# A change to a kernel

A Trainium2 kernel in raw Bass. Each change is traced through the code before it is run; then its result is given, and at the end why.

## The inputs

The reference program's inputs, by name, type and shape:

~~~text
x: float32 [16, 512, 512]
cond_2048: float32 [16, 1024]
mask_BxS_ik0: int32 [16, 512]
mask_BxSx1_fk1: float32 [16, 512, 1]
L0_cond_norm_scale: float32 [512]
L0_cond_norm_bias: float32 [512]
L0_cond_Wq: float32 [512, 512]
L0_cond_bq: float32 [512]
L0_cond_Wk: float32 [512, 512]
L0_cond_bk: float32 [512]
L0_cond_Wv: float32 [512, 512]
L0_cond_bv: float32 [512]
L0_cond_film_emb_W: float32 [1024, 1024]
L0_cond_film_emb_b: float32 [1024]
L0_cond_film_norm_scale: float32 [512]
L0_cond_film_norm_bias: float32 [512]
L0_cond_film_out_W: float32 [512, 512]
L0_cond_film_out_b: float32 [512]
L1_cond_ln_w: float32 [512]
L1_cond_ln_b: float32 [512]
L1_cond_Wq: float32 [512, 512]
L1_cond_bq: float32 [512]
L1_cond_Wk: float32 [512, 512]
L1_cond_bk: float32 [512]
L1_cond_Wv: float32 [512, 512]
L1_cond_bv: float32 [512]
L1_cond_W_emb: float32 [1024, 1024]
L1_cond_b_emb: float32 [1024]
L1_cond_ln2_w: float32 [512]
L1_cond_ln2_b: float32 [512]
L1_cond_W_out: float32 [512, 512]
L1_cond_b_out: float32 [512]
~~~

## The kernel

This version passes the check below. Parts that the changes do not touch are left out, as marked.

~~~python
from contextlib import ExitStack
import concourse.bass as bass
from concourse import mybir
F32, F16, BF16, I32 = mybir.dt.float32, mybir.dt.float16, mybir.dt.bfloat16, mybir.dt.int32
ALU = mybir.AluOpType
ACT = mybir.ActivationFunctionType
AX = mybir.AxisListType
P = 128
B, T, D, E = 16, 512, 512, 1024
NT, NC, NE = T // P, D // P, E // P
HEADS = (16, 8)
EPS = 1e-5
# ... lines 13 to 17 left out
SHIFT = 0.5
WK, WQ, WV, WO = range(4)
HI, LO = 0, 1
G, LNB = 0, 4
NV = 8
# ... lines 23 to 25 left out
YBANK = (6, 7, 5, 3)
FILM, VAL = 4, 5
SPREADS = ((0, WK), (0, WQ), (0, WV), (0, WO), (0, FILM), (1, FILM), (1, WK), (1, WQ), (1, WV), (1, WO))
PROJ, TR, SPARE, TAIL = 0, 3, 4, 5
BIAS_BANK, FILM_BANK = ((5, 6, 7), (SPARE,) * 3), ((5, 6), (SPARE,) * 2)
def build(nc, x, cond, mask0, mask1, w, vec, out):
    with ExitStack() as ctx:
        def sb(name, shape, dt):
            return ctx.enter_context(nc.sbuf_tensor(name, shape, dt))
        def sem(name):
            return ctx.enter_context(nc.semaphore(name))
        wsp = [sb(f"wsp{L}", [P, 4, 2, NC, D], F16) for L in range(2)]
        xin = [sb(f"xin{L}", [P, NT, D], F32) for L in range(2)]
        xr = [sb(f"xr{L}", [P, NT, D], F32) for L in range(2)]
        xh = sb("xh", [P, NT, D], F32)
# ... lines 41 to 43 left out
        qf = sb("qf", [P, 3, D], F32)
        khl = sb("khl", [P, 2, 2, T], F16)
# ... lines 46 to 55 left out
        madd = sb("madd", [P, T], F32)
        bo = sb("bo", [P, D], F32)
# ... lines 58 to 62 left out
        cols = sb("cols", [P, 2 * NV], F32)
        tab = [sb(f"tab{L}", [P, B, NT], F32) for L in range(2)]
        vms = sb("vms", [P, NT], F32)
# ... lines 66 to 72 stand in the diff
        rk = sb("rk", [P, NC], F32)
        nqmax = sb("nqmax", [P, NT, 16], F32)
        rq = sb("rq", [P, NT, 16], F32)
# ... lines 76 to 79 left out
        xnb = sb("xnb", [P, 2, NT], F32)
# ... lines 81 to 85 left out
        ps = ctx.enter_context(nc.psum_tensor("ps", [P, 8, 512], F32))
# ... lines 87 to 90 left out
        AM, AR, S, INV = 0, 6, 12, 18
        CK, CQ, CV, CO, EPSY, CM = 24, 25, 26, 27, 28, 29
        TMP = 30
        def raw(m, L=1):
            return wsp[L][:, m].rearrange("p a k n -> p (a k n)").bitcast(F32).rearrange("p (k n) -> p k n", k=NC)
# ... lines 96 to 98 left out
        weights = ((raw(0), raw(1), raw(2), raw(3)), (raw(1), raw(2), raw(3), raw(WK, 0)))
        qrow = qT[:, :, :, :].rearrange("p a k n -> p (a k n)").bitcast(F32).rearrange("p (k n) -> p k n", k=NC)
        brow = ([qrow[0:1, m, :] for m in range(3)], [raw(0)[0:1, m + 1, :] for m in range(3)])
        nvec = (af[:, :], raw(0)[:, 0, :])
# ... lines 103 to 108 stand in the diff
            return quarters[L][q].rearrange("p t n -> p (t n)").rearrange("p (k n) -> p k n", k=NE)
        s_x, s_rows, s_bc, s_small, s_mask = sem("s_x"), sem("s_rows"), sem("s_bc"), sem("s_small"), sem("s_mask")
# ... lines 111 to 117 stand in the diff
        pe_bias, pe_film, act_abs, act_whi, act_wsc, dve_wlo, pool_wlo, dve_film = (
            sem(n) for n in ("pe_bias", "pe_film", "act_abs", "act_whi", "act_wsc", "dve_wlo", "pool_wlo", "dve_film"))
        dve_spread, pe_max, dve_biasq = sem("dve_spread"), sem("pe_max"), sem("dve_biasq")
        dve_scale, dve_bias = sem("dve_scale"), sem("dve_bias")
        dve_shift = sem("dve_shift")
        dve_keys, dve_emb, dve_fread = (sem(n) for n in ("dve_keys", "dve_emb", "dve_fread"))
        dve_prep = sem("dve_prep")
        pe_k, pe_q, pe_v = (sem(f"pe_{n}") for n in ("k", "q", "v"))
        pe_at, pe_y, pe_o = (sem(f"pe_{n}") for n in ("at", "y", "o"))
        act_xn, act_xhi, act_ke, act_khi, act_qe, act_qhi, act_vhi = (sem(f"act_{n}") for n in ("xn", "xhi", "ke", "khi", "qe", "qhi", "vhi"))
        act_ahi, act_th, act_hhi = (sem(f"act_{n}") for n in ("ahi", "th", "hhi"))
        dve_xst, dve_xag, dve_xvar = (sem(f"dve_{n}") for n in ("xst", "xag", "xvar"))
        dve_kmax, dve_knan, dve_ksum, dve_klo, dve_kb, dve_kb1 = (sem(f"dve_{n}") for n in ("kmax", "knan", "ksum", "klo", "kb", "kb1"))
        dve_q, dve_qmax, dve_qs, dve_rq = (sem(f"dve_{n}") for n in ("q", "qmax", "qs", "rq"))
        dve_vlo, dve_af, dve_alo = (sem(f"dve_{n}") for n in ("vlo", "af", "alo"))
        dve_yst, dve_yag, dve_fa, dve_fb = (sem(f"dve_{n}") for n in ("yst", "yag", "fa", "fb"))
        dve_h, dve_o = sem("dve_h"), sem("dve_o")
        pool_vm, pool_qn, pool_qlo, pool_xr, pool_xstd, pool_xmu, pool_xnb, pool_xlo, pool_yvar, pool_ystd, pool_madd, pool_hlo = (
            sem(f"pool_{n}") for n in ("vm", "qn", "qlo", "xr", "xstd", "xmu", "xnb", "xlo", "yvar", "ystd", "madd", "hlo"))
        def c1(L, j):
            return sc[L][:, j:j + 1]
# ... lines 139 to 155 left out
        def reused(u, n):
            return not (isinstance(u, int) and u < n)
# ... lines 158 to 160 left out
        @block.sync
        def _(sp):
            for L in range(2):
# ... lines 164 to 176 stand in the diff
                sp.wait_ge(s_rows, 16 * 4)
                sp.wait_ge(pool_xlo, n0)
# ... lines 179 to 185 stand in the diff
                sp.wait_ge(s_rows, 16 * 4)
                sp.wait_ge(dve_klo, n0)
                if c == 0 and reused(u, 1):
                    sp.wait_ge(pe_at, n1)
                sp.dma_start_transpose(Ks[:, :, :, P * c:P * c + P].rearrange("p a t n -> p (a t) n"),
                                       khl[:, c % 2].rearrange("p a n -> p (a n)")).then_inc(s_kt[c], 16)
# ... lines 192 to 251 left out
            def load_film(q):
                if q == 3:
                    sp.wait_ge(pe_film, 1)
                sp.dma_start(quarter(0, q), w[0][4].rearrange("(k p) n -> p k n", p=P)[:, :, 256 * q:256 * q + 256]).then_inc(s_film[0][q], 16)
            def moves(u, side, A, Bu, N, N2):
# ... lines 257 to 280 left out
                if Bu is None:
                    store_film_rows(0)
                load_film_rows(u, *A)
                if Bu:
# ... lines 285 to 295 stand in the diff
            def plain_step(u):
                moves(u, u % 2, unit(u), unit(u - 1) if u else None, unit(u + 1) if u < 2 * B - 1 else None,
                      unit(u + 2) if u < 2 * B - 2 else None)
# ... lines 299 to 323 left out
        def _(pool):
            def tt(o, a, b, op):
                return nc.gpsimd.tensor_tensor(o, a, b, op)
# ... lines 327 to 345 left out
            def weight_lo(L, m):
                pool.wait_ge(act_wsc, 1 if L == 0 else m + 2)
                for k in range(NC):
                    low = tt(wsp[L][:, m, LO, k, :], wraw(L, m)[:, k, :], wsp[L][:, m, HI, k, :], ALU.subtract)
                low.then_inc(pool_wlo, 1)
            def mask_add(u, L):
                n = count(pool, 16 * (u + 1))
                pool.wait_ge(pool_const, 4)
                pool.wait_ge(s_mask, n)
                if L == 0:
                    pool.tensor_scalar(madd[:, :], madd[:, :].bitcast(I32), 1.0, MASKED, ALU.is_equal, ALU.mult).then_inc(pool_madd, 1)
                else:
                    pool.wait_ge(dve_keys, 2)
                    pool.tensor_scalar(madd[:, :], madd[:, :], 1.0, c1(1, CM), ALU.subtract, ALU.mult).then_inc(pool_madd, 1)
            def x_std(u):
# ... lines 361 to 363 left out
                tt(xr_std[:, :], xvar[:, :], mhalf[:, :], ALU.pow).then_inc(pool_xstd, 1)
                pool.wait_ge(pool_xstd, u + 1)
                tt(xnb[:, 0, :], xmv[:, :, 0], xr_std[:, :], ALU.mult).then_inc(pool_xmu, 1)
                n = count(pool, u + 1)
                pool.wait_ge(s_rows, 16 * 4)
                pool.wait_ge(pool_xmu, n)
# ... lines 370 to 376 stand in the diff
                    pool.wait_ge(pool_const, 4)
                    pool.wait_ge(s_store[t], n)
                tt(xr[side][:, t, :], xin[side][:, t, :], bo[:, :], ALU.add).then_inc(pool_xr, 1)
            def step(u, side, A, Bu, N, extra={}):
                v = u - 1
                def also(name):
                    if name in extra:
                        extra[name]()
                def query_norm(t):
                    pool.wait_ge(dve_rq, 4 * u + t + 1)
                    pool.wait_ge(act_qe, 4 * u + t + 1)
                    tt(heads(qf[:, t % 3, :], A[0]), heads(qf[:, t % 3, :], A[0]), per_head(rq[:, t], A[0]), ALU.mult).then_inc(pool_qn, 1)
                def query_lo(t):
                    pool.wait_ge(act_qhi, 4 * u + t + 1)
                    tt(qhl[:, t % 2, LO, :], qf[:, t % 3, :], qhl[:, t % 2, HI, :], ALU.subtract).then_inc(pool_qlo, 1)
# ... lines 392 to 394 left out
                def y_std(t):
                    pool.wait_ge(dve_yag, 4 * v + t + 1)
                    tt(yvar[:, t:t + 1], ymv[:, t, 1:2], c1(Bu[0], EPSY), ALU.add).then_inc(pool_yvar, 1)
                    pool.wait_ge(pool_yvar, 4 * v + t + 1)
                    tt(yr_std[:, t:t + 1], yvar[:, t:t + 1], mhalf[:, 0:1], ALU.pow).then_inc(pool_ystd, 1)
                if A:
                    pool.wait_ge(s_x, 16 * (u + 1))
                    if A[0] == 1:
                        pool.wait_ge(s_bo, 16 * 2)
                    elif Bu is None:
                        pool.wait_ge(s_bo, 16)
                    elif not reused(u, 2):
                        pool.wait_ge(pe_film, 3)
                    for t in range(NT):
# ... lines 409 to 414 stand in the diff
                    if N:
# ... lines 416 to 426 stand in the diff
                if A:
                    query_norm(0)
                    query_lo(0)
                if Bu:
# ... lines 431 to 437 left out
                if A:
                    query_norm(2)
                    query_lo(2)
                    query_norm(3)
                    query_lo(3)
# ... lines 443 to 457 stand in the diff
            for u in range(30, 33):
                plain_step(u)
# ... lines 460 to 472 stand in the diff
                if L == 1:
                    if m == WK:
                        act.wait_ge(pe_bias, 6)
                        act.wait_ge(s_fst, 16 * 2)
                    else:
# ... lines 478 to 483 stand in the diff
                        last = nc.scalar.activation(wraw(L, m)[:, k, :], wraw(L, m)[:, k, :], ACT.Copy, scale=gs[:, m, k:k + 1])
                    last.then_inc(act_wsc, 1)
# ... lines 486 to 502 stand in the diff
                def key_exp(c):
                    act.wait_ge(dve_kmax, 4 * u + c + 1)
                    nc.scalar.activation(kf[:, c, :], kf[:, c, :], ACT.Exp, bias=nkmax[:, c:c + 1], scale=-1.0,
                                         accum_out=ksum[:, c:c + 1]).then_inc(act_ke, 1)
                def query_exp(t):
                    act.wait_ge(dve_q, 4 * u + t + 1)
                    nc.scalar.activation(qf[:, t % 3, :], qf[:, t % 3, :], ACT.Exp, scale=c1(A[0], CQ)).then_inc(act_qe, 1)
# ... lines 510 to 523 left out
                def k_hi(c):
                    act.wait_ge(dve_ksum, u + 1)
                    if c >= 2:
                        act.wait_ge(s_kt[c - 2], 16 * u + 16)
                    elif reused(u, 1):
                        act.wait_ge(s_kt[c + 2], 16 * u)
                    nc.scalar.activation(khl[:, c % 2, HI, :], kf[:, c, :], ACT.Copy, scale=rk[:, c:c + 1]).then_inc(act_khi, 1)
# ... lines 531 to 537 left out
                def q_hi(t):
# ... lines 539 to 543 left out
                    nc.scalar.activation(qhl[:, t % 2, HI, :], qf[:, t % 3, :], ACT.Copy).then_inc(act_qhi, 1)
                def x_next(t):
                    x_norm(u + 1, 1 - side, t)
                    x_hi(u + 1, t)
                def also(name):
                    if name in extra:
# ... lines 550 to 574 stand in the diff
                    v_hi(1)
                    k_hi(3)
# ... lines 577 to 583 stand in the diff
                act.wait_ge(dve_af, v + 1)
                if reused(u, 2):
                    act.wait_ge(pe_y, 4 * v)
                nc.scalar.activation(As[:, HI, :], af[:, :], ACT.Copy).then_inc(act_ahi, 1)
# ... lines 588 to 623 left out
                if A:
# ... lines 625 to 630 left out
                    k_hi(3)
                also("end")
            def load_weight(L, m):
# ... lines 634 to 641 stand in the diff
            for t in range(NT):
# ... lines 643 to 648 stand in the diff
                load_film(q)
            def film_late():
                act.wait_ge(pe_film, 5)
                load_film(3)
            def second_weight(m):
                act.wait_ge(pe_film, 8)
                load_weight(1, m)
            def last_weight():
                act.wait_ge(pe_k, 4 * B)
# ... lines 658 to 666 stand in the diff
                      15: {"key1": lambda: split_weight(1, WV), "end": last_weight}, 16: {"end": lambda: split_weight(1, WO)}}
            for u in range(18):
                plain_step(u, extras.get(u, {}))
# ... lines 670 to 675 left out
        def _(dve):
            ts, stt, tt = nc.vector.tensor_scalar, nc.vector.scalar_tensor_tensor, nc.vector.tensor_tensor
            steps = [0]
            def link(ins):
# ... lines 680 to 687 stand in the diff
                n = SPREADS.index((L, j))
                dve.wait_ge(pe_max, n + 1)
                link(nc.vector.reduce_max(c1(L, AR + j), ps[:, SPARE, 0:P], AX.X))
            def power(L, src, j, scale=SHIFT * D):
# ... lines 692 to 696 left out
            def weight_shift(L, m):
                dve.wait_ge(pe_bias, 3 * L + m + 1)
                for k in range(NC):
                    g = cols[:, NV * L + G + k:NV * L + G + k + 1]
# ... lines 701 to 718 stand in the diff
                    if m == WO:
                        dve.wait_ge(act_wsc, 1)
                    else:
                        dve.wait_ge(dve_wlo, m + 1)
# ... lines 723 to 730 stand in the diff
            def key_constants(L):
                link(ts(c1(L, CM), c1(L, S + WK), XS, 1.0e6, ALU.mult, ALU.mult))
                ts(c1(L, CK), c1(L, INV + WK), -1.0 / XS, None, ALU.mult).then_inc(dve_keys, 1)
            def query_constants(L):
                ts(c1(L, CQ), c1(L, INV + WQ), 1.0 / XS, None, ALU.mult).then_inc(dve_biasq, 1)
                dve.wait_ge(dve_biasq, L + 1)
            def value_constants(L):
                link(ts(c1(L, CV), c1(L, INV + WV), 1.0 / XS, None, ALU.mult))
                power(L, c1(L, AR + WV), VAL, (1.0 + SHIFT) * D * SHIFT * D)
                link(ts(c1(L, TMP + 2), c1(L, S + VAL), PS, None, ALU.mult))
                link(tt(c1(L, TMP + 2), c1(L, TMP + 2), c1(L, TMP + 2), ALU.mult))
                link(ts(c1(L, EPSY), c1(L, TMP + 2), EPS, None, ALU.mult))
                link(ts(tab[L][:, :, 0:NT], tab[L][:, :, 0:NT], c1(L, S + VAL), c1(L, CV), ALU.mult, ALU.mult))
                nc.vector.tensor_copy(c1(L, TMP + 3), c1(L, EPSY)).then_inc(dve_prep, 1)
            def film_read(L, half):
# ... lines 746 to 749 left out
                source = ps[0:B, FILM_BANK[L][half], :]
                if half == 0:
# ... lines 752 to 768 stand in the diff
                power(L, c1(L, AR + FILM), FILM)
                ts(film_rows[L], film_rows[L], sc[L][0:B, S + FILM:S + FILM + 1], 0.5, ALU.mult, ALU.mult).then_inc(dve_film, 1)
            def output_constant(L):
                link(tt(c1(L, CO), c1(L, INV + WO), c1(L, INV + FILM), ALU.mult))
            def x_stats(w, side, t):
                if t == 0:
                    dve.wait_ge(s_x, 16 * (w + 1))
                nc.vector.bn_stats(xbs[:, t, :], xin[side][:, t, :]).then_inc(dve_xst, 1)
# ... lines 777 to 786 left out
            def all_masked(u, b):
                dve.wait_ge(pool_madd, u + 1)
                nc.vector.reduce_max(nan0[:, 0:1], madd[:, :], AX.X).then_inc(dve_kb1, 1)
                dve.wait_ge(dve_kb1, b + 1)
                ts(nan0[:, 1:2], nan0[:, 0:1], 10.0, 0.0, ALU.mult, ALU.mult).then_inc(dve_kb, 1)
            def step(u, side, A, Bu, N, extra={}):
                v = u - 1
                order = MIXED if Bu else PLAIN
                def key_max(c):
                    n, masked = (count(dve, m) for m in (4 * u + c + 1, u + 1))
                    dve.wait_ge(s_rows, 16 * 4)
                    dve.wait_ge(pe_k, n)
                    if c == 0:
                        dve.wait_ge(pool_madd, masked)
                    nc.vector.tensor_tensor_reduce(out=kf[:, c, :], in0=ps[:, bank(order, "k", c), :], in1=madd[:, :], scale=c1(A[0], CK), scalar=FAR,
                                                   op0=ALU.add, op1=ALU.min, accum_out=nkmax[:, c:c + 1]).then_inc(dve_kmax, 1)
# ... lines 803 to 825 left out
                def key_sum():
                    n = count(dve, u + 1)
                    dve.wait_ge(act_ke, 4 * u + 4)
                    ts(ksum[:, :], ksum[:, :], 1.0 / PS, nan0[:, 1:2] if A[0] == 0 else 0.0, ALU.mult, ALU.add).then_inc(dve_knan, 1)
                    dve.wait_ge(s_rows, 16 * 4)
                    dve.wait_ge(dve_knan, n)
                    nc.vector.reciprocal(rk[:, :], ksum[:, :]).then_inc(dve_ksum, 1)
# ... lines 833 to 864 left out
                def v_lo(t):
                    dve.wait_ge(act_vhi, 4 * u + t + 1)
                    stt(Vs[:, LO, t, :], ps[:, bank(order, "v", t), :], vms[:, t:t + 1], Vs[:, HI, t, :], ALU.mult, ALU.subtract).then_inc(dve_vlo, 1)
                def k_lo(c):
                    dve.wait_ge(act_khi, 4 * u + c + 1)
                    stt(khl[:, c % 2, LO, :], kf[:, c, :], rk[:, c:c + 1], khl[:, c % 2, HI, :], ALU.mult, ALU.subtract).then_inc(dve_klo, 1)
                def output(t):
# ... lines 872 to 874 left out
                    stt(xr[1 - side][:, t, :], ps[:, YBANK[t], :], c1(Bu[0], CO), xr[1 - side][:, t, :], ALU.mult, ALU.add).then_inc(dve_o, 1)
                def also(name):
# ... lines 877 to 918 stand in the diff
                    x_stats(u + 1, 1 - side, 0)
                    x_stats(u + 1, 1 - side, 1)
# ... lines 921 to 928 left out
                stt(af[:, :].rearrange("p (c n) -> p c n", n=P), ps[:, TAIL, :].rearrange("p (c n) -> p c n", n=P), 1.0 / PS,
                    diag[Bu[0]][:, :].rearrange("p (c n) -> p c n", c=1).to_broadcast((P, NC, P)), ALU.mult, ALU.mult).then_inc(dve_af, 1)
# ... lines 931 to 995 left out
            def condition():
# ... lines 997 to 1001 left out
                ts(vtmp[0:B, 0, :], vtmp[0:B, 0, :], 1.0, None, ALU.add).then_inc(dve_emb, 1)
# ... lines 1003 to 1011 left out
                dve.wait_ge(dve_emb, 2)
            columns()
# ... lines 1014 to 1050 stand in the diff
            def second_norm():
                dve.wait_ge(s_fst, 16 * 2)
                norm_vectors(1)
# ... lines 1054 to 1059 left out
            def scale_value():
                weight_scale(1, WV)
                value_constants(1)
            def scale_output():
                weight_scale(1, WO)
# ... lines 1065 to 1074 stand in the diff
                      14: {"start": lambda: weight_bound(1, WV), "key1": scale_value},
                      16: {"key1": lambda: weight_bound(1, WO), "late": scale_output}}
            for u in range(18):
# ... lines 1078 to 1081 left out
            for u in range(30, 33):
                plain_step(u)
        @block.tensor
        def _(pe):
# ... lines 1086 to 1092 stand in the diff
                        pe.wait_ge(dve_film, 2)
                    else:
                        pe.wait_ge(dve_shift, 3 + m)
# ... lines 1096 to 1098 left out
                mm(into, part[0:1, :], brow[L][m], start=False, stop=True).then_inc(pe_bias, 1)
            def column_max(L, j):
                pe.wait_ge(dve_spread, SPREADS.index((L, j)) + 1)
                if L == 1 and j == WK:
                    pe.wait_ge(dve_shift, 6)
                elif L == 1 and j < FILM:
                    pe.wait_ge(dve_scale, 4 + j)
                mm(ps[:, SPARE, 0:P], part[:, :], spread[:, :], start=True, stop=True).then_inc(pe_max, 1)
            def film(L, half):
# ... lines 1108 to 1112 left out
                for q in (2 * half, 2 * half + 1):
                    pe.wait_ge(s_film[L][q], 16)
                    for k in range(NE):
                        last = mm(ps[0:B, FILM_BANK[L][half], 256 * (q % 2):256 * (q % 2) + 256], embT[:, k, :], quarter(L, q)[:, k, :],
                                  start=(k == 0), stop=(k == NE - 1))
                    last.then_inc(pe_film, 1)
            def step(u, side, A, Bu, N, extra={}):
# ... lines 1120 to 1153 left out
                def queries(t):
                    free("q", t)
                    if t == 0:
                        wait_split(pe, A[0], WQ)
                    W = wsp[A[0]][:, WQ]
                    product(bank(order, "q", t), lambda a, k: xT[side][:, a, k, P * t:P * t + P], lambda b, k: W[:, b, k, :]).then_inc(pe_q, 1)
# ... lines 1160 to 1165 left out
                def attention():
# ... lines 1167 to 1174 left out
                    for c in range(NC):
                        n = 0
                        for a, b in PRODUCTS:
                            for t in range(NT):
                                last = mm(ps[:, TAIL, P * c:P * c + P], st[:, a, t, P * c:P * c + P], mv[:, b, t, P * c:P * c + P],
# ... lines 1180 to 1182 left out
                def ys(t):
# ... lines 1184 to 1192 left out
                    for c in range(NC):
                        for n, (a, b) in enumerate(PRODUCTS):
                            last = mm(ps[:, YBANK[t], P * c:P * c + P], qT[:, a, c, P * t:P * t + P], As[:, b, P * c:P * c + P],
                                      start=(n == 0), stop=(n == 2))
                    last.then_inc(pe_y, 1)
                def output(t):
                    pe.wait_ge(s_ht[t], 16 * (v + 1))
                    if t == 0:
                        wait_split(pe, Bu[0], WO)
                    pe.wait_ge(dve_fa, 4 * v + t + 1)
                    W = wsp[Bu[0]][:, WO]
                    product(YBANK[t], lambda a, k: hT[:, a, k, P * t:P * t + P], lambda b, k: W[:, b, k, :]).then_inc(pe_o, 1)
                def also(name):
                    if name in extra:
# ... lines 1207 to 1226 stand in the diff
                attention()
                if A:
                    keys(1)
# ... lines 1230 to 1247 left out
                    output(t)
            pe.wait_ge(pool_const, 6)
# ... lines 1250 to 1255 stand in the diff
                nc.tensor.transpose(ps[:, TR, B * k:B * k + B], gb[0:B, k // 4, P * (k % 4):P * (k % 4) + P], ident[0:B, 0:B])
            for L in range(2):
                for t in range(NT):
# ... lines 1259 to 1274 stand in the diff
            for u in range(18):
                plain_step(u, extras.get(u, {}))
# ... lines 1277 to 1283 left out
_VEC = [dict(g="norm_scale", lnb="norm_bias", fs="film_norm_scale", fb="film_norm_bias", bk="bk", be="film_emb_b", bq="bq", bv="bv",
             bo="film_out_b"),
        dict(g="ln_w", lnb="ln_b", fs="ln2_w", fb="ln2_b", bk="bk", be="b_emb", bq="bq", bv="bv", bo="b_out")]
def kernel(**inputs):
# ... lines 1288 to 1300 left out
    mask0, mask1 = dram("mask_BxS_ik0"), dram("mask_BxSx1_fk1", (B, T))
    w = [[dram(n) for n in names] for names in _W]
    vec = [{k: dram(f"L{L}_cond_{n}") for k, n in names.items()} for L, names in enumerate(_VEC)]
# ... lines 1304 to 1307 left out
~~~

## The check

Each version is built for the chip and then run in the instruction-level simulator with its race detector on. The run must end, and the outputs must be finite and agree with the reference within bounds. A version can fail by a data race, a semaphore race, a deadlock, NaN or inf, wrong values, a read of memory that it has not written, or a refusal by the build. The simulator fills memory that was never written with NaN and refuses most reads of bytes that still belong to an earlier tile.

## Change 1, to the kernel above

~~~diff
--- before.py
+++ after.py
@@ -66,7 +66,7 @@
         sc = [sb(f"sc{L}", [P, 40], F32) for L in range(2)]
         gs = sb("gs", [P, 4, NC], F32)
         gabs = sb("gabs", [P, NC], F32)
-        kam = sb("kam", [P, 2, NC], F32)
+        kam = sb("kam", [P, 4, NC], F32)
         nan0 = sb("nan0", [P, 2], F32)
         nkmax = sb("nkmax", [P, NC], F32)
         ksum = sb("ksum", [P, NC], F32)
@@ -103,6 +103,10 @@
         frow = ([th[0:B, 0, :], th[0:B, 1, :], gb[0:B, 0, :], gb[0:B, 1, :]], [raw(0)[0:B, i, :] for i in range(4)])
         film_rows = (th[0:B, :, :].rearrange("p a n -> p (a n)"), raw(0)[0:B, 0:2, :].rearrange("p a n -> p (a n)"))
         xhl = [xh[:, 2 + i, :].bitcast(F16).rearrange("p (a n) -> p a n", a=2) for i in range(2)]
+        def x_full(w, t):
+            return qf[:, t - 2, :] if t >= 2 and not reused(w, 1) else xh[:, t % 2, :]
+        def x_parts(w, t):
+            return khl[:, t - 2] if t >= 2 and not reused(w, 1) else xhl[t % 2]
         def wraw(L, m):
             return weights[L][m]
         def quarter(L, q):
@@ -111,7 +115,7 @@
         s_w = [[sem(f"s_w{L}_{m}") for m in range(4)] for L in range(2)]
         s_film = [[sem(f"s_film{L}_{q}") for q in range(4)] for L in range(2)]
         s_store = [sem(f"s_store{t}") for t in range(NT)]
-        s_bc1, s_bo = sem("s_bc1"), sem("s_bo")
+        s_bck, s_bc1, s_bo, act_part = sem("s_bck"), sem("s_bc1"), sem("s_bo"), sem("act_part")
         s_frow, s_fst, s_gb = sem("s_frow"), sem("s_fst"), sem("s_gb")
         s_xt, s_kt, s_qt, s_ht = ([sem(f"s_{n}{t}") for t in range(NT)] for n in ("xt", "kt", "qt", "ht"))
         pool_const, dve_pro, act_pro, pe_pro = sem("pool_const"), sem("dve_pro"), sem("act_pro"), sem("pe_pro")
@@ -164,13 +168,16 @@
                 for j, name in ((G, "g"), (LNB, "lnb")):
                     r = NV * L + j
                     sp.dma_start(rows[r:r + 4, :], vec[L][name].rearrange("(r p) -> r p", p=P)).then_inc(s_rows, 16)
+            sp.dma_start(brow[0][WK], vec[0]["bk"].rearrange("(a n) -> a n", a=1)).then_inc(s_bck, 16)
             sp.dma_start(xin[0][:, :, :], x_rows[0]).then_inc(s_x, 16)
+            sp.dma_start(madd[:, :].bitcast(I32), mask0[0:1, :].to_broadcast((P, T))).then_inc(s_mask, 16)
             sp.dma_start(gb[0:B, :, :].rearrange("p a n -> p (a n)"), cond).then_inc(s_small, 16)
             sp.dma_start(vtmp[0:B, 0, :].bitcast(I32), mask0).then_inc(s_small, 16)
             sp.dma_start(vtmp[0:B, 1, :], mask1).then_inc(s_small, 16)
-            for m, name in enumerate(("bk", "bq", "bv")):
+            for m, name in ((WQ, "bq"), (WV, "bv")):
                 sp.dma_start(brow[0][m], vec[0][name].rearrange("(a n) -> a n", a=1)).then_inc(s_bc, 16)
-            sp.dma_start(madd[:, :].bitcast(I32), mask0[0:1, :].to_broadcast((P, T))).then_inc(s_mask, 16)
+            for m in (WQ, WV):
+                sp.dma_start(raw(m), w[0][m].rearrange("(k p) n -> p k n", p=P)).then_inc(s_w[0][m], 16)
             def x_move(w, t, side):
                 n0 = count(sp, 4 * w + t + 1)
                 n1 = count(sp, 4 * w - 7 + t)
@@ -179,7 +186,7 @@
                 if reused(w, 2):
                     sp.wait_ge(pe_v, n1)
                 sp.dma_start_transpose(xT[side][:, :, :, P * t:P * t + P].rearrange("p a k n -> p (a k) n"),
-                                       xhl[t % 2].rearrange("p a n -> p (a n)")).then_inc(s_xt[t], 16)
+                                       x_parts(w, t).rearrange("p a n -> p (a n)")).then_inc(s_xt[t], 16)
             def key_move(u, c):
                 n0 = count(sp, 4 * u + c + 1)
                 n1 = count(sp, u)
@@ -285,11 +292,12 @@
                     store(v, 1 - side, *Bu)
             for t in range(NT):
                 x_move(0, t, 0)
+            load_film(0)
+            load_film(1)
             sp.dma_start(xin[1][:, :, :], x_rows[1]).then_inc(s_x, 16)
-            for q in range(3):
-                load_film(q)
+            sp.dma_start(bo[:, :], vec[0]["bo"].rearrange("(a n) -> a n", a=1).to_broadcast((P, D))).then_inc(s_bo, 16)
+            load_film(2)
             sp.dma_start(raw(WO), w[0][WO].rearrange("(k p) n -> p k n", p=P)).then_inc(s_w[0][WO], 16)
-            sp.dma_start(bo[:, :], vec[0]["bo"].rearrange("(a n) -> a n", a=1).to_broadcast((P, D))).then_inc(s_bo, 16)
             sp.wait_ge(pe_pro, 2)
             film_vectors(0)
             load_film(3)
@@ -370,7 +378,7 @@
                 pool.tensor_scalar(xnb[:, 1, :], xnb[:, 0, :], -1.0, SHIFT * XS, ALU.mult, ALU.add).then_inc(pool_xnb, 1)
             def x_lo(w, t):
                 pool.wait_ge(act_xhi, 4 * w + t + 1)
-                tt(xhl[t % 2][:, LO, :], xh[:, t % 2, :], xhl[t % 2][:, HI, :], ALU.subtract).then_inc(pool_xlo, 1)
+                tt(x_parts(w, t)[:, LO, :], x_full(w, t), x_parts(w, t)[:, HI, :], ALU.subtract).then_inc(pool_xlo, 1)
             def residual(u, side, t):
                 if reused(u, 2):
                     n = count(pool, 16 * (u - 1))
@@ -409,6 +417,24 @@
                         residual(u, side, t)
                 if N:
                     x_std(u + 1)
+                if Bu is None:
+                    x_lo(1, 0)
+                    x_lo(1, 1)
+                    pool.wait_ge(dve_prep, 1)
+                    pool.tensor_copy(vms[:, :], tab[0][:, 0, 0:4]).then_inc(pool_vm, 1)
+                    query_norm(0)
+                    x_lo(1, 2)
+                    query_lo(0)
+                    query_norm(1)
+                    x_lo(1, 3)
+                    query_lo(1)
+                    query_norm(2)
+                    also("query2")
+                    query_lo(2)
+                    query_norm(3)
+                    query_lo(3)
+                    mask_add(1, 0)
+                    return
                 if Bu:
                     y_std(0)
                 for t in range(NT):
@@ -416,11 +442,10 @@
                         x_lo(u + 1, t)
                     if Bu and t < 3:
                         y_std(t + 1)
-                if A:
+                if A and Bu:
                     pool.wait_ge(dve_prep, A[0] + 1)
-                    if Bu:
-                        pool.wait_ge(act_vhi, 4 * u)
-                        pool.wait_ge(dve_vlo, 4 * u)
+                    pool.wait_ge(act_vhi, 4 * u)
+                    pool.wait_ge(dve_vlo, 4 * u)
                     pool.tensor_copy(vms[:, :], tab[A[0]][:, bass.ds(A[1], 1), 0:4].rearrange("p a c -> p (a c)")).then_inc(pool_vm, 1)
                 if Bu:
                     h_lo(0)
@@ -443,15 +468,15 @@
                     if N:
                         mask_add(u + 1, N[0])
                 also("end")
+            mask_add(0, 0)
             x_std(0)
             for t in range(NT):
                 x_lo(0, t)
-            mask_add(0, 0)
             def plain_step(u, extra={}):
                 step(u, u % 2, unit(u) if u < 2 * B else None, unit(u - 1) if u else None, unit(u + 1) if u < 2 * B - 1 else None, extra)
             lows = {0: (0, WO), 13: (1, WK), 14: (1, WQ), 15: (1, WV), 16: (1, WO)}
             for u in range(18):
-                plain_step(u, {"end": lambda: weight_lo(*lows[u])} if u in lows else {})
+                plain_step(u, {"end" if u else "query2": lambda: weight_lo(*lows[u])} if u in lows else {})
             with pool.Fori(9, 15) as i:
                 step(2 * i, 0, (1, 2 * i - 16), (1, 2 * i - 17), (1, 2 * i - 15))
                 step(2 * i + 1, 1, (1, 2 * i - 15), (1, 2 * i - 16), (1, 2 * i - 14))
@@ -460,13 +485,9 @@
         @block.scalar
         def _(act):
             def weight_abs(m):
-                if m < WO:
-                    act.wait_ge(dve_shift, m + 1)
-                else:
-                    act.wait_ge(s_w[0][m], 16)
-                act.wait_ge(dve_spread, 1 if m == WQ else 3)
+                act.wait_ge(s_w[0][m], 16)
                 for k in range(NC):
-                    last = nc.scalar.activation(wsp[0][:, m, LO, k, :], wraw(0, m)[:, k, :], ACT.Abs, accum_out=kam[:, 1, k:k + 1])
+                    last = nc.scalar.activation(wsp[0][:, m, LO, k, :], wraw(0, m)[:, k, :], ACT.Abs, accum_out=kam[:, m, k:k + 1])
                 last.then_inc(act_abs, 1)
             def split_weight(L, m):
                 act.wait_ge(dve_scale, 4 * L + m + 1)
@@ -478,6 +499,8 @@
                         act.wait_ge(pool_wlo, m + 1)
                 for k in range(NC):
                     last = nc.scalar.activation(wsp[L][:, m, HI, k, :], wraw(L, m)[:, k, :], ACT.Copy, scale=gs[:, m, k:k + 1])
+                    if L == 0 and m < WO and k < NC - 1:
+                        last.then_inc(act_part, 1)
                 last.then_inc(act_whi, 1)
                 if L == 1 or m == WO:
                     for k in range(NC):
@@ -486,17 +509,15 @@
             def x_norm(w, side, t):
                 if t == 0:
                     act.wait_ge(pool_xnb, w + 1)
-                if t >= 2 or reused(w, 1):
+                if reused(w, 1):
                     act.wait_ge(pool_xlo, 4 * w + t - 1)
-                nc.scalar.activation(xh[:, t % 2, :], xin[side][:, t, :], ACT.Identity, bias=xnb[:, 1, t:t + 1],
+                nc.scalar.activation(x_full(w, t), xin[side][:, t, :], ACT.Identity, bias=xnb[:, 1, t:t + 1],
                                      scale=xr_std[:, t:t + 1]).then_inc(act_xn, 1)
             def x_hi(w, t):
-                if t >= 2:
-                    act.wait_ge(s_xt[t - 2], 16 * w + 16)
-                elif reused(w, 1):
-                    act.wait_ge(s_xt[t + 2], 16 * w)
+                if reused(w, 1):
+                    act.wait_ge(s_xt[(t + 2) % NT], 16 * w + 16 * (t // 2))
                 act.wait_ge(act_xn, 4 * w + t + 1)
-                nc.scalar.activation(xhl[t % 2][:, HI, :], xh[:, t % 2, :], ACT.Copy).then_inc(act_xhi, 1)
+                nc.scalar.activation(x_parts(w, t)[:, HI, :], x_full(w, t), ACT.Copy).then_inc(act_xhi, 1)
             def step(u, side, A, Bu, N, extra={}):
                 v = u - 1
                 order = MIXED if Bu else PLAIN
@@ -550,25 +571,25 @@
                         extra[name]()
                 if Bu is None:
                     key_exp(0)
-                    also("key0")
+                    split_weight(0, WQ)
                     key_exp(1)
-                    also("key1")
                     key_exp(2)
+                    key_exp(3)
+                    split_weight(0, WV)
+                    k_hi(0)
+                    k_hi(1)
+                    weight_abs(WO)
                     x_next(0)
-                    key_exp(3)
+                    query_exp(0)
                     x_next(1)
-                    k_hi(0)
+                    query_exp(1)
                     x_next(2)
-                    k_hi(1)
-                    x_next(3)
-                    query_exp(0)
-                    query_exp(1)
-                    also("query1")
                     q_hi(0)
                     query_exp(2)
+                    x_next(3)
                     q_hi(1)
                     query_exp(3)
-                    also("queries")
+                    split_weight(0, WO)
                     v_hi(0)
                     k_hi(2)
                     q_hi(2)
@@ -577,7 +598,6 @@
                     v_hi(2)
                     q_hi(3)
                     v_hi(3)
-                    also("end")
                     return
                 if A:
                     key_exp(0)
@@ -634,8 +654,8 @@
                 act.dma_start(wraw(L, m), w[L][m].rearrange("(k p) n -> p k n", p=P)).then_inc(s_w[L][m], 16)
             def load_film(q):
                 act.dma_start(quarter(1, q), w[1][4].rearrange("(k p) n -> p k n", p=P)[:, :, 256 * q:256 * q + 256]).then_inc(s_film[1][q], 16)
-            for m in (WK, WQ, WV):
-                load_weight(0, m)
+            load_weight(0, WK)
+            weight_abs(WK)
             act.wait_ge(s_small, 48)
             nc.scalar.activation(th[0:B, :, :].rearrange("p a n -> p (a n)"), gb[0:B, :, :].rearrange("p a n -> p (a n)"),
                                  ACT.Tanh, scale=0.5).then_inc(act_pro, 1)
@@ -643,6 +663,7 @@
                 x_norm(0, 0, t)
                 x_hi(0, t)
             split_weight(0, WK)
+            weight_abs(WQ)
             def film_early(q):
                 act.wait_ge(dve_wlo, 3)
                 act.wait_ge(pool_wlo, 1)
@@ -658,9 +679,7 @@
                 load_weight(1, WO)
             def plain_step(u, extra={}):
                 step(u, u % 2, unit(u) if u < 2 * B else None, unit(u - 1) if u else None, unit(u + 1) if u < 2 * B - 1 else None, extra)
-            extras = {0: {"key0": lambda: weight_abs(WQ), "key1": lambda: split_weight(0, WQ),
-                          "query1": lambda: split_weight(0, WV), "queries": lambda: weight_abs(WO), "end": lambda: split_weight(0, WO)},
-                      2: {"end": lambda: film_early(0)}, 3: {"key1": lambda: film_early(1), "end": lambda: film_early(2)},
+            extras = {2: {"end": lambda: film_early(0)}, 3: {"key1": lambda: film_early(1), "end": lambda: film_early(2)},
                       4: {"end": film_late},
                       6: {"key1": lambda: second_weight(WK), "end": lambda: second_weight(WQ)}, 7: {"key1": lambda: second_weight(WV)},
                       12: {"end": lambda: split_weight(1, WK)}, 14: {"key1": lambda: split_weight(1, WQ)},
@@ -680,8 +699,9 @@
                 steps[0] += 1
                 ins.then_inc(dve_pro, 1)
                 dve.wait_ge(dve_pro, steps[0])
-            def spread_max(L, j, row=0):
+            def spread_max(L, j):
                 if j < FILM:
+                    row = j if L == 0 else 0
                     link(nc.vector.reduce_max(c1(L, AM + j), kam[:, row, :], AX.X))
                 ts(spread[:, :], ident[:, :], c1(L, AM + j), None, ALU.mult).then_inc(dve_spread, 1)
             def largest(L, j):
@@ -701,18 +721,27 @@
                     ins = stt(wraw(L, m)[:, k, :], wraw(L, m)[:, k, :], g, ps[:, BIAS_BANK[L][m], :], ALU.mult, ALU.add)
                 ins.then_inc(dve_shift, 1)
             def weight_bound(L, m):
-                if L == 0 and m in (WQ, WO):
-                    dve.wait_ge(act_abs, 1 if m == WQ else 2)
-                    spread_max(L, m, 1)
-                    return
                 if m < WO:
                     dve.wait_ge(dve_shift, 3 * L + m + 1)
                 else:
                     dve.wait_ge(s_w[L][m], 16)
                 link(nc.vector.tensor_reduce(kam[:, 0, :], wraw(L, m), AX.X, ALU.max, apply_absolute_value=True))
                 spread_max(L, m)
+            def row_bound(m):
+                if m == WV:
+                    dve.wait_ge(s_w[0][m], 16)
+                    link(nc.vector.tensor_reduce(kam[:, m, :], wraw(0, m), AX.X, ALU.max, apply_absolute_value=True))
+                else:
+                    dve.wait_ge(act_abs, (WK, WQ, WO).index(m) + 1)
+                if m < WO:
+                    g = cols[:, G:G + NC]
+                    link(tt(kam[:, m, :], kam[:, m, :], g, ALU.mult))
+                    link(stt(kam[:, m, :], kam[:, m, :], -1.0, kam[:, m, :], ALU.mult, ALU.max))
             def weight_scale(L, m):
                 largest(L, m)
+                if L == 0 and m < WO:
+                    link(nc.vector.tensor_reduce(c1(L, TMP + 5), ps[:, BIAS_BANK[L][m], :], AX.X, ALU.max, apply_absolute_value=True))
+                    link(stt(c1(L, AR + m), c1(L, TMP + 5), 1.0 / (SHIFT * D), c1(L, AR + m), ALU.mult, ALU.add))
                 power(L, c1(L, AR + m), m)
                 if L == 1:
                     dve.wait_ge(act_whi, m + 1)
@@ -723,8 +752,11 @@
                 ts(gs[:, m, :], mhalf[:, 0:NC], 0.0, c1(L, S + m), ALU.mult, ALU.add).then_inc(dve_scale, 1)
             def weight_lo(L, m):
                 dve.wait_ge(dve_scale, 4 * L + m + 1)
-                dve.wait_ge(act_whi, 4 * L + m + 1)
                 for k in range(NC):
+                    if L == 0 and k < NC - 1:
+                        dve.wait_ge(act_part, 3 * m + k + 1)
+                    else:
+                        dve.wait_ge(act_whi, 4 * L + m + 1)
                     ins = stt(wsp[L][:, m, LO, k, :], wraw(L, m)[:, k, :], gs[:, m, k:k + 1], wsp[L][:, m, HI, k, :],
                               ALU.mult, ALU.subtract)
                 ins.then_inc(dve_wlo, 1)
@@ -752,17 +784,22 @@
                     stt(f[2], source, 1.0, f[2], ALU.add, ALU.add).then_inc(dve_fread, 1)
                 else:
                     tt(f[3], source, f[3], ALU.add).then_inc(dve_fread, 1)
-            def film(L):
+            def film_rows_first(L):
                 f = frow[L]
                 link(nc.vector.memset(c1(L, AM + FILM), 0.0))
                 dve.wait_ge(dve_fread, 2 * L + 2)
                 link(tt(f[1], f[2], f[1], ALU.mult))
                 tt(f[0], f[2], f[0], ALU.mult)
                 link(tt(f[1], f[1], f[3], ALU.add))
+            def film_rows_second(L):
+                f = frow[L]
                 stt(f[2], f[0], -1.0, f[0], ALU.mult, ALU.max)
                 link(stt(f[3], f[1], -1.0, f[1], ALU.mult, ALU.max))
                 link(stt(f[2], f[2], ROOT, f[3], ALU.mult, ALU.add))
                 link(nc.vector.reduce_max(sc[L][0:B, AM + FILM:AM + FILM + 1], f[2], AX.X))
+            def film(L):
+                film_rows_first(L)
+                film_rows_second(L)
                 spread_max(L, FILM)
             def film_scale(L):
                 largest(L, FILM)
@@ -877,42 +914,50 @@
                     if name in extra:
                         extra[name]()
                 if Bu is None:
-                    also("start")
                     key_max(0)
-                    x_stats(1, 1, 0)
-                    x_stats(1, 1, 1)
-                    also("key0")
+                    row_bound(WV)
+                    weight_scale(0, WQ)
+                    query_constants(0)
+                    spread_max(0, WV)
+                    weight_lo(0, WQ)
                     key_max(1)
-                    also("key1")
+                    weight_shift(0, WV)
                     key_max(2)
-                    x_stats(1, 1, 2)
-                    x_stats(1, 1, 3)
+                    key_max(3)
+                    weight_scale(0, WV)
+                    value_constants(0)
+                    key_sum()
+                    for t in range(NT):
+                        x_stats(1, 1, t)
                     x_mean(1)
-                    key_max(3)
-                    also("keys")
-                    key_sum()
+                    weight_lo(0, WV)
                     query_max(0)
                     query_shift(0)
-                    also("query0")
                     k_lo(0)
                     query_after(1)
                     k_lo(1)
+                    row_bound(WO)
+                    spread_max(0, WO)
                     query_after(2)
-                    also("query2")
                     query_after(3)
-                    also("query3")
+                    weight_scale(0, WO)
                     query_total(3)
                     query_part(3)
                     query_factor(3)
-                    also("queries")
+                    film_read(0, 0)
+                    film_read(0, 1)
                     v_lo(0)
                     k_lo(2)
+                    film_rows_first(0)
                     v_lo(1)
+                    film_rows_second(0)
+                    spread_max(0, FILM)
+                    v_lo(2)
+                    k_lo(3)
                     all_masked(1, 1)
-                    k_lo(3)
-                    v_lo(2)
                     v_lo(3)
-                    also("end")
+                    film_scale(0)
+                    output_constant(0)
                     return
                 also("start")
                 if N:
@@ -1014,37 +1059,19 @@
             for t in range(NT):
                 x_stats(0, 0, t)
             x_mean(0)
+            all_masked(0, 0)
+            row_bound(WK)
+            spread_max(0, WK)
             condition()
             weight_shift(0, WK)
-            weight_bound(0, WK)
             weight_scale(0, WK)
             weight_lo(0, WK)
             key_constants(0)
             dve.wait_ge(dve_keys, 1)
-            all_masked(0, 0)
+            weight_shift(0, WQ)
+            row_bound(WQ)
+            spread_max(0, WQ)
             embedding()
-            def query_scale():
-                weight_bound(0, WQ)
-            def query_constant():
-                weight_scale(0, WQ)
-                query_constants(0)
-            def value_shift():
-                weight_lo(0, WQ)
-                weight_shift(0, WV)
-            def value_scale():
-                weight_scale(0, WV)
-                value_constants(0)
-            def value_low():
-                weight_lo(0, WV)
-                film_read(0, 0)
-                weight_bound(0, WO)
-            def output_scale():
-                weight_scale(0, WO)
-                film_read(0, 1)
-            def film_end():
-                film(0)
-                film_scale(0)
-                output_constant(0)
             def second_film():
                 film_read(1, 1)
                 film(1)
@@ -1065,10 +1092,7 @@
                 output_constant(1)
             def plain_step(u, extra={}):
                 step(u, u % 2, unit(u) if u < 2 * B else None, unit(u - 1) if u else None, unit(u + 1) if u < 2 * B - 1 else None, extra)
-            extras = {0: {"start": lambda: weight_shift(0, WQ), "key0": query_scale, "key1": query_constant, "keys": value_shift,
-                          "query0": lambda: weight_bound(0, WV), "query2": value_scale, "query3": value_low, "queries": output_scale,
-                          "end": film_end},
-                      5: {"start": lambda: film_read(1, 0)}, 6: {"start": second_film, "key1": lambda: film_scale(1)},
+            extras = {5: {"start": lambda: film_read(1, 0)}, 6: {"start": second_film, "key1": lambda: film_scale(1)},
                       8: {"start": second_norm}, 9: {"start": lambda: weight_shift(1, WK)}, 10: {"start": lambda: weight_shift(1, WQ)},
                       11: {"start": lambda: weight_shift(1, WV)}, 12: {"start": lambda: weight_bound(1, WK), "key1": scale_key},
                       13: {"start": lambda: weight_bound(1, WQ), "key1": scale_query},
@@ -1086,7 +1110,12 @@
             mm = nc.tensor.matmul
             def bias(L, m):
                 pe.wait_ge(s_w[L][m], 16)
-                pe.wait_ge(s_bc if L == 0 else s_bc1, 16 * 3)
+                if L == 1:
+                    pe.wait_ge(s_bc1, 16 * 3)
+                elif m == WK:
+                    pe.wait_ge(s_bck, 16)
+                else:
+                    pe.wait_ge(s_bc, 16 * 2)
                 pe.wait_ge(dve_bias, L + 1)
                 if L == 1:
                     if m == WK:
@@ -1207,20 +1236,20 @@
                         extra[name]()
                 if Bu is None:
                     keys(0)
+                    bias(0, WV)
+                    column_max(0, WQ)
                     keys(1)
                     keys(2)
-                    also("key2")
+                    column_max(0, WV)
                     keys(3)
-                    also("keys")
-                    queries(0)
-                    queries(1)
-                    queries(2)
-                    also("query2")
-                    queries(3)
-                    also("queries")
+                    film(0, 0)
+                    for t in range(NT):
+                        queries(t)
+                    column_max(0, WO)
+                    film(0, 1)
                     for t in range(NT):
                         values(t)
-                    also("end")
+                    column_max(0, FILM)
                     return
                 if A:
                     keys(0)
@@ -1250,6 +1279,7 @@
             pe.wait_ge(s_rows, 16 * 4)
             nc.tensor.transpose(ps[:, TR, 0:2 * NV], rows, ident[0:2 * NV, 0:2 * NV]).then_inc(pe_pro, 1)
             bias(0, WK)
+            column_max(0, WK)
             bias(0, WQ)
             pe.wait_ge(dve_emb, 1)
             for k in range(NE):
@@ -1259,16 +1289,9 @@
                     c = (NE + NT * L + t) * B
                     last = nc.tensor.transpose(ps[:, TR, c:c + B], vtmp[0:B, L, P * t:P * t + P], ident[0:B, 0:B])
             last.then_inc(pe_pro, 1)
-            column_max(0, WK)
-            bias(0, WV)
-            def rest_of_film():
-                film(0, 1)
-                column_max(0, WO)
             def plain_step(u, extra={}):
                 step(u, u % 2, unit(u) if u < 2 * B else None, unit(u - 1) if u else None, unit(u + 1) if u < 2 * B - 1 else None, extra)
-            extras = {0: {"key2": lambda: column_max(0, WQ), "keys": lambda: film(0, 0), "query2": lambda: column_max(0, WV),
-                          "queries": rest_of_film, "end": lambda: column_max(0, FILM)},
-                      4: {"query0": lambda: film(1, 0)}, 5: {"query0": lambda: film(1, 1)}, 6: {"key1": lambda: column_max(1, FILM)},
+            extras = {4: {"query0": lambda: film(1, 0)}, 5: {"query0": lambda: film(1, 1)}, 6: {"key1": lambda: column_max(1, FILM)},
                       8: {"query0": lambda: bias(1, WK)}, 9: {"query0": lambda: bias(1, WQ)}, 10: {"query0": lambda: bias(1, WV)},
                       12: {"key1": lambda: column_max(1, WK)}, 13: {"key1": lambda: column_max(1, WQ)},
                       14: {"key1": lambda: column_max(1, WV)}, 16: {"query0": lambda: column_max(1, WO)}}
~~~

### Trace

1. The hunks in order.
- `kam` grows from 2 to 4 rows.
- `x_full`/`x_parts` put tiles 2 and 3 of w=0 into `qf[:, 0..1]` and `khl[:, 0..1]`.
- New semaphores `s_bck`, `act_part`.
- sync: `bk` goes to `s_bck`, the mask load moves up, `s_bc` now gets two DMAs, raw WQ/WV loads move here; film and `bo` loads are reordered.
- pool: `x_lo` uses the new views, step 0 gets its own sequence, and `mask_add(0, 0)` moves first.
- scalar: `weight_abs` waits only for `s_w`; `split_weight` increments `act_part`; `x_norm`/`x_hi` waits change; step 0 is reordered; `weight_abs(WK)` and `weight_abs(WQ)` enter the prologue.
- vector: `row_bound` is new; `weight_scale` adds a PSUM term; `weight_lo` is finer; step 0 and the prologue are reordered.
- tensor: bias waits change, and column maxima, `bias(0, WV)` and film move.

2. Do the borrowed `qf` and `khl` slots have all their readers ordered? x_full(0,2) is `qf[:, 0]`; x_parts(0,2) is `khl[:, 0]`, shape [128, 2, 512], the shape of `xhl[i]`. Act writes HI, pool writes LO after `act_xhi`, and sync transposes after `pool_xlo`. The next writer of `khl[:, 0]` is `k_hi(0)`, behind `dve_ksum`, which follows `act_ke` 4, `dve_kmax` 4 and `pe_k` 4. Key c fills a full T row of `kf`, so keys need all four tiles of `xT`; the `s_xt` wait in `keys` is in lines left out. `qf` is next written by `query_shift(0)`, later still on the vector queue.

3. Do the new `x_hi` waits count correctly? For w=1: t=0 waits `s_xt[2]` ≥ 16, t=1 `s_xt[3]` ≥ 16, t=2 `s_xt[0]` ≥ 32, t=3 `s_xt[1]` ≥ 32. `xhl[0]` was last read by x_move(0,0), counted on `s_xt[0]` rather than `s_xt[2]`; that is covered by the key chain of step 2, which act passes in `key_exp` before `x_next(0)`. For w=2, t=0 waits `s_xt[2]` ≥ 32, the last reader of that slot. `x_norm(1, ·, 0)` waits `pool_xlo` ≥ 3, past x_lo(0,0). These counts hold.

4. Bias counts: `s_bck` gets 16 from one DMA, and `pe.wait_ge(s_bc, 16 * 2)` is the total of two. The Trainium skill's DMA page says only the full count means landed, and both waits are for the full count.

5. `act_part`: three increments per m for m = WK, WQ, WV, so `3 * m + k + 1` is 1..3, 4..6, 7..9, with k=3 on `act_whi`. One in-order engine increments them in the order waited for.

6. Who reads and writes raw weights, now that Abs works on the unshifted rows? `weight_shift` writes in place:
`ins = stt(wraw(L, m)[:, k, :], wraw(L, m)[:, k, :], g, ps[:, BIAS_BANK[L][m], :], ...)`.
`weight_abs` on act reads the same bytes: `activation(wsp[0][:, m, LO, k, :], wraw(0, m)[:, k, :], ACT.Abs, ...)`. Its old guard `act.wait_ge(dve_shift, m + 1)` is removed, leaving `act.wait_ge(s_w[0][m], 16)`. Each m therefore needs Abs finished before the shift.
- WK: vector runs `row_bound(WK)`, which waits `act_abs` ≥ 1, then `condition()`, then `weight_shift(0, WK)`. Ordered.
- WV: `row_bound(WV)` is a vector reduction, earlier on the same queue than `weight_shift(0, WV)`, with a `link` wait behind it. Ordered.
- WO: no shift.
- WQ: vector runs `weight_shift(0, WQ)` first, and only then `row_bound(WQ)`, where `act_abs` ≥ 2 is awaited. The opposite order from WK.

7. Does something else order WQ's Abs against that shift? Act's queue is `weight_abs(WK)`, x work, `split_weight(0, WK)`, `weight_abs(WQ)`. The last act event vector has seen before `weight_shift(0, WQ)` is `act_whi` ≥ 1, from the k=3 piece of `weight_lo(0, WK)`. That fires at the end of `split_weight(0, WK)`, exactly before `weight_abs(WQ)` starts. Vector then does one stt, `key_constants(0)`, a wait on `dve_keys`, and the shift, whose only wait is `dve.wait_ge(pe_bias, 2)`.

8. Could `pe_bias` 2 imply `act_abs` 2? PE issues `bias(0, WK)`, `column_max(0, WK)`, `bias(0, WQ)`. The printed waits of `bias` for layer 0 are `s_w`, `s_bck` (WK) or `s_bc` (WQ, WV), and `dve_bias`; `column_max(0, WK)` waits `dve_spread` ≥ 1, reached after `act_abs` 1 only. Lines 1096 to 1098 are left out. The second `act_abs` is named only in `row_bound(WQ)`, after the shift. In the other direction, act waits for no `dve_shift` either. So act reads `raw(WQ)` (four 512-column pieces) while vector rewrites the same four pieces, with no edge either way. The architecture page of the Trainium skill says engines run in parallel and order only through semaphores. This is an unordered read and write of `raw(WQ)`.

9. Consequence for values: if Abs saw shifted rows, `row_bound` would multiply by g again and `weight_scale` would add the bias term again. The bound might be off, but that depends on timing; the unordered access does not.

10. Remaining places, PSUM. `weight_scale(0, WK/WQ/WV)` reads banks 5, 6, 7 on vector, one PSUM input each. film(0,0) writes bank 5 after keys, which need the WK split that follows the scale. film(0,1) writes bank 6 after queries, which need the WQ split in the same way. Bank 7 gets `bias(0, WV)` once, awaited through `pe_bias` 3. `TMP + 5` is column 35 of 40.

11. Spread order on vector: WK, WQ, WV, WO, FILM, the order of `SPREADS`, and PE's `column_max` calls match. Each refill of `spread` follows the `pe_max` wait of the previous one: `spread_max(0, WV)` after `weight_scale(0, WQ)`, WO after WV's, FILM after WO's.

12. Does anything hang first? Vector `all_masked(0, 0)` needs `pool_madd` 1, and pool now does `mask_add(0, 0)` first. `row_bound(WO)` needs `act_abs` 3; act's `weight_abs(WO)` needs only `s_w` and precedes `x_next(0)`. Pool's `query2` needs `act_wsc` 1 from `split_weight(0, WO)`, after `query_exp(3)`; that needs `dve_scale` 4, which vector gives after `query_after(3)`; `q_hi(2)` comes later on act. Pool's `x_lo(1, 2)` needs `x_next(2)`, placed before `q_hi(0)` on act, and `x_lo(1, 3)` needs `q_hi(1)`'s predecessors only. No cycle shows in the printed lines.

13. Weighing: counts, banks and the step-0 queues hold on the printed lines. The WQ Abs against `weight_shift(0, WQ)` has no ordering in either direction, in the prologue, so it is met early on every schedule. The forecast is a data race on `raw(WQ)`; wrong values would be only a possible sequel.

Verdict before the run: it fails with a data race (chance of passing: 5 in 100).

### Result

The version failed with a data race.

~~~text
RaceCondition: Single-core race (core 0)
WRITE(wsp1) without proper synchronization with prior op READ(wsp1) which is Activation instruction #19, but this WRITE is only synchronized with Activation instructions through #18.
Prior Instruction I-4205 : ACT Activation wait:S[s_w0_1]>=16 out=[dt.float16@wsp0_set+6144:[[16384, 128], [1, 512]], dt.float32@kam_set+4:[[16, 128], [1, 1]]] in=[dt.float32@wsp1_set+2048:[[8192, 128], [1, 512]], 0, 1, 0] func=ActivationFunctionType.Abs 
Current Instruction I-6577 : DVE TensorScalarPtr wait:S[pe_bias]>=2 out=[dt.float32@wsp1_set+2048:[[8192, 128], [1, 512]]] in=[dt.float32@wsp1_set+2048:[[8192, 128], [1, 512]], dt.float32@cols_set:[[16, 128], [1, 1]], dt.float32@ps_set+3072:[[4096, 128], [1, 512]]] op0=AluOpType.mult reverse0=False op1=AluOpType.add reverse1=False apply_transpose=False is_tensor_scalar_addr=False is_scalar_tensor_tensor=True is_tensor_tensor_scan=False negate_second_output=False 
~~~

## Trying a fix

Steps 6 to 8 found this fault. I-4205 is the Abs of `weight_abs(WQ)`, waiting on `s_w0_1`; I-6577 is the DVE write of `weight_shift(0, WQ)`, waiting on `pe_bias` 2. The shift must follow `act_abs` 2, which `row_bound(WQ)` already awaits.

~~~diff
--- before.py
+++ after.py
@@ -1069,6 +1069,6 @@
             key_constants(0)
             dve.wait_ge(dve_keys, 1)
+            row_bound(WQ)
             weight_shift(0, WQ)
-            row_bound(WQ)
             spread_max(0, WQ)
             embedding()
~~~

The wait for `act_abs` 2 now precedes every write of `weight_shift(0, WQ)`, as it already does for WK. The wait can be met: `weight_abs(WQ)` needs `s_w[0][WQ]` and the end of `split_weight(0, WK)`, whose `dve_scale` 1 comes earlier on the vector queue. No count or buffer changes, and `spread_max(0, WQ)` still follows. The remaining risk is a fault that this race hid, perhaps in step 0 or the borrowed slots, where left-out lines matter. Chance of passing: 83 in 100.

The patched version passed the check.

The run confirms that awaiting `act_abs` 2 before `weight_shift(0, WQ)` cures the race in the simulator; the patched version was not run on a chip. It reorders two vector calls and keeps the rest of the change. For WK the matching wait is for `act_abs` 1. It gives up only the shift running beside Abs, the unsafe overlap. `spread_max(0, WQ)` still sits behind the shift, though of these two calls it needs only `row_bound(WQ)`. The printed lines show no second place to mend.

## Why change 1 failed

The deciding rule, from the message and the Trainium skill's architecture overview, is that engines run in parallel and only semaphores order them. Before the change, `act.wait_ge(dve_shift, m + 1)` put Abs after the shift; with the bound now taken from unshifted rows, the order has to be the reverse. A chip has the same hazard: Abs could read shifted rows and give a wrong bound, depending on timing (not run).

The trace in hindsight. The forecast of the trace was right. Step 6 decided it by setting the order for WQ against the other three weights, and step 7 found the last act event that vector had awaited, which the message's "through #18" matches. Recounted, the waits of step 3 and the column of `TMP + 5` in step 10 hold.

Step 8 left open lines inside `bias`; the result settles that no edge comes from there. Step 2 rests on left-out lines for the `s_xt` wait in `keys` and for what `query_shift(0)` writes. The patched version differs only in the order of `weight_shift(0, WQ)` and `row_bound(WQ)` in the vector prologue, and it keeps the rest of what steps 2 to 5 and 10 to 12 examined, so the check settles those doubts in the simulator only. No second fault showed.

To carry over. When a change turns a reader from "after the in-place update" to "before it" and drops its wait, check for each buffer that its reads are ordered before the first write to the bytes they read, by a wait of the updating engine on the reader's semaphore, by a chain of waits that implies it or, where one engine does both, by an explicit drain between them, not merely before the result is used.
